# A change to a kernel

A Trainium2 kernel in raw Bass. Each change is traced through the code before it is run; then its result is given, and at the end why.

## The inputs

From the reference program:

~~~python
kernel_name = 'mk_xattn_ffn_d1_seqx_r8_8a40aa'
~~~

The reference program's inputs, by name, type and shape:

~~~text
x: float32 [4, 256, 128]
ctx_768: float32 [4, 256, 96]
L0_xattn_q_w: float32 [128, 128]
L0_xattn_q_b: float32 [128]
L0_xattn_kv_w: float32 [96, 256]
L0_xattn_kv_b: float32 [256]
L0_xattn_proj_w: float32 [128, 128]
L0_xattn_proj_b: float32 [128]
L0_ffn_ln1_w: float32 [128]
L0_ffn_ln2_w: float32 [128]
L0_ffn_Wq: float32 [128, 128]
L0_ffn_bq: float32 [128]
L0_ffn_Wk: float32 [128, 32]
L0_ffn_bk: float32 [32]
L0_ffn_Wv: float32 [128, 32]
L0_ffn_bv: float32 [32]
L0_ffn_qn_w: float32 [8]
L0_ffn_kn_w: float32 [8]
L0_ffn_Wg: float32 [8, 8]
L0_ffn_bg: float32 [8]
L0_ffn_Wo: float32 [128, 128]
L0_ffn_bo: float32 [128]
L0_ffn_Wr: float32 [128, 8]
L0_ffn_br: float32 [8]
L0_ffn_W1: float32 [8, 128, 512]
L0_ffn_b1: float32 [8, 512]
L0_ffn_W2: float32 [8, 256, 128]
L0_ffn_b2: float32 [8, 128]
~~~

## The kernel

This version passes the check below. Parts that the changes do not touch are left out, as marked.

~~~python
import numpy as np
import concourse.bass as bass
from concourse import mybir
from contextlib import ExitStack
B, T, C = 4, 256, 128
CD = 96
H, HD = 16, 8
G = 4
E, HID = 8, 256
P = 128
TT = T // P
NT = B * TT
QKV = C + 2 * G * HD
NPART = 3
ROWS = NPART * NPART * HD
KROWS = 96
MROWS = KROWS + 2
RING = 3
# ... lines 19 to 21 left out
HALF = H // 2
BEATS = H // 4 * TT
SCALE = HD ** -0.5
NEWTON = 3
ET = NT + E - 1
SKIP = 1 << 20
# ... lines 28 to 33 stand in the diff
C_QB, C_KB, C_LN1, C_LN2, C_QN, C_KN, C_BG, C_P, C_VB = 0, 1, 2, 3, 4, 5, 6, 7, 8
NCOL = C_VB + 1
N_I, N_BEF = 0, P
NNUM = N_BEF + E * E
R_PB, R_BQKV, R_BO, R_BR = 0, C, C + QKV, 2 * C + QKV
NROW = R_BR + E
def transformer(nc, x, ctxT, cols, rows, wq, wk, wv, wp, wqkv, wg, wo, wr, w1, w2, ident, tri, rope,
# ... lines 41 to 45 left out
    with ctx:
        NE = 2 * B
        def sb(name, shape, dt=fp32):
            return ctx.enter_context(nc.sbuf_tensor(name, shape, dt))
        def ps(name, cols):
            return ctx.enter_context(nc.psum_tensor(name, [P, cols], fp32))
        def sem(name):
            return ctx.enter_context(nc.semaphore(name))
        X = sb("X", [P, NT, C])
        CT = sb("CT", [CD, B * T])
        COL = sb("COL", [P, NCOL])
        ROW = sb("ROW", [P, NROW])
        WQ, WK, WV = sb("WQ", [C, C]), sb("WK", [CD, C]), sb("WV", [CD, C])
# ... lines 59 to 62 left out
        ID = sb("ID", [P, P])
        IDB = sb("IDB", [P, P], bf16)
        TRI = sb("TRI", [P, P])
# ... lines 66 to 68 left out
        NEGHALF = sb("NEGHALF", [P, 64])
# ... lines 70 to 72 left out
        NUM = sb("NUM", [P, NNUM])
        BEFB = sb("BEFB", [P, P], bf16)
        PARTB = sb("PARTB", [P, P], bf16)
        ONEB = sb("ONEB", [P, P], bf16)
# ... lines 77 to 79 left out
        VBT = sb("VBT", [C, P])
# ... lines 81 to 84 left out
        MV1 = sb("MV1", [P, NT, 2])
        ST = sb("ST", [P, NT, 6])
        SM1 = sb("SM1", [P, NT])
        XN = sb("XN", [P, NT, C])
        XNT = [sb(f"XNT{i}", [C, T]) for i in range(2)]
        QKF = [sb(f"QKF{i}", [P, 2, T]) for i in range(2)]
        R1 = [sb(f"R1{i}", [P, 2, T]) for i in range(2)]
        PT = [sb(f"PT{i}", [P, NPART, 2, T], bf16) for i in range(2)]
        QA = [sb(f"QA{i}", [P, H, T], bf16) for i in range(RING)]
        KA = [sb(f"KA{i}", [P, H, T], bf16) for i in range(RING)]
        VA = [sb(f"VA{i}", [P, TT, H, 32]) for i in range(B)]
        VB = [sb(f"VB{i}", [P, TT, G, 32]) for i in range(B)]
# ... lines 97 to 140 left out
        BASEB = sb("BASEB", [P, E], bf16)
# ... lines 142 to 144 left out
        NROOM = H * T // 2 // HROW
        HOMES = [words(A[e % RING]) for e, A in ((NE - 3, KA), (NE - 3, QA), (NE - 2, KA))]
        WJ = [VA[i][:, :, :, :].rearrange("p k h c -> p (k h c)")[:, 0:W1C] for i in range(WRING)]
        HJ = [sb(f"HJ{i}", [C, P]) for i in range(2)]
# ... lines 149 to 154 stand in the diff
        MX = [MXX[:, 512 * i:512 * i + 512] for i in range(2)]
        O = ps("O", 512)
# ... lines 157 to 171 stand in the diff
        va_zero = sem("va_zero")
        dve_step = sem("dve_step")
# ... lines 174 to 185 left out
        rstd1 = sem("rstd1")
        xn = sem("xn")
        xn_t = sem("xn_t")
        xnt = sem("xnt")
        qk_ps = sem("qk_ps")
        v_ps = sem("v_ps")
        va = sem("va")
# ... lines 193 to 200 stand in the diff
        k_out = [sem(f"k_out{c}") for c in range(NPART)]
        q_stacked = [sem(f"q_stacked{i}") for i in range(RING)]
        k_stacked = [sem(f"k_stacked{i}") for i in range(RING)]
# ... lines 204 to 285 left out
        def attention_at(now, behind=0.0):
# ... lines 287 to 297 left out
        def half_done(now, behind=0.0):
# ... lines 299 to 308 left out
        def routing(now, lag=0):
# ... lines 310 to 314 left out
        def rows_of(j, lo, hi):
            first = HROW * (j % NROOM)
# ... lines 317 to 337 left out
        def load_keys(queue, e, c):
            nk, k_e = (H, k_rows[e]) if e < B else (G, k2_rows[e - B])
            queue.wait_ge(k_out[c], 16 * (e + 1))
            queue.dma_start(KA[e % RING][c:ROWS:NPART, 0:nk, :].rearrange("p h t -> p (h t)"),
                            k_e[c].rearrange("i (d h) t -> (i d) (h t)", h=nk)).then_inc(k_stacked[e % RING], 16)
        @block.sync
        def _(sp):
            sp.dma_start(X[:, 0:TT, :], x[:, 0:TT, :]).then_inc(ld["x0"], 16)
            sp.dma_start(CT[:, 0:T], ctxT[:, 0:T]).then_inc(ld["ctx0"], 16)
            sp.dma_start(WK[:, :], wk).then_inc(ld["wk"], 16)
            sp.dma_start(COL[:, :], cols).then_inc(ld["cols"], 16)
            sp.dma_start(X[:, TT:NT, :], x[:, TT:NT, :]).then_inc(ld["x1"], 16)
            sp.dma_start(CT[:, T:B * T], ctxT[:, T:B * T]).then_inc(ld["ctx"], 16)
            sp.dma_start(WV[:, :], wv).then_inc(ld["wv"], 16)
            def ones_rows(i):
                sp.wait_ge(padded_k[i], 1)
                sp.wait_ge(padded_q[i], 1)
                sp.dma_start(KA[i][KROWS:MROWS, :, :].rearrange("p h t -> p (h t)").bitcast(fp32),
                             ones_row.broadcast_to([MROWS - KROWS, H * T // 2])).then_inc(ld["pad"], 16)
            def heads_of_k(e):
                return H if e < B else G
            def k_store(e, c):
                nk, k_e = heads_of_k(e), k_rows[e] if e < B else k2_rows[e - B]
                sp.dma_start(k_e[c].rearrange("i p t -> p i t"),
                             PT[e % 2][0:nk * HD, c, 1, None, :].broadcast_to([nk * HD, NPART, T])).then_inc(k_out[c], 16)
            def q_store(e, c):
                sp.dma_start(q_rows[e, c], PT[e % 2][:, c, 0, :]).then_inc(q_out[c], 16)
            def q_load(e, c):
                n = NPART * HD
                sp.wait_ge(q_out[c], 16 * (e + 1))
# ... lines 368 to 373 stand in the diff
                    q_store(e, c)
                    k_store(e, c)
            def stacks_in(e):
                if e >= RING:
                    sp.wait_ge(scores, halves_before(e - RING + 1, 0))
                for c in range(NPART):
# ... lines 380 to 397 left out
            for c, ready in enumerate((part1, part2, part3)):
                sp.wait_ge(ready, 1)
                k_store(0, c)
# ... lines 401 to 408 stand in the diff
            stack(1)
            ones_rows(2)
# ... lines 411 to 417 left out
            sp.dma_start(REV[:, :], revs.broadcast_to([P, E])).then_inc(ld["rev"], 16)
            sp.dma_start(NUM[:, :], numbers.broadcast_to([P, NNUM])).then_inc(ld["num"], 16)
            expert_weights(0)
            def fill_rooms(lo, hi):
                sp.wait_ge(fill_ready, FILLS // 2)
                sp.dma_start(rooms[lo * P:hi * P].rearrange("(p a k) c -> p a (k c)", p=P, k=FILLS),
                             FILL[:, None, :, :].rearrange("p a k c -> p a (k c)")
                             .broadcast_to([P, (hi - lo) // FILLS, FILLS * HROW])).then_inc(filled, 16)
# ... lines 426 to 436 left out
            sp.wait_ge(k_stacked[4 % RING], 16 * NPART * ring_uses(4))
# ... lines 438 to 465 left out
        def _(pool):
            n = [0]
            def link(ins):
                n[0] += 1
                ins.then_inc(pool_step, 1)
                pool.wait_ge(pool_step, n[0])
# ... lines 472 to 479 stand in the diff
                    last = pool.memset(words(A)[:, n * i:n * i + n], 0.0)
                last.then_inc(cleared, 1)
            def zero_values(V_, nh):
                link(pool.memset(V_[:, :, :, :], 0.0))
                v = V_[:, :, :, :].rearrange("p k (r s j) c -> p (k r) s j c", s=2, j=nh // 4)
                for s in range(2):
                    pool.memset(v[:, :, s, :, 16 + s:17 + s], 1.0).then_inc(va_zero, 1)
            def ln1_rstd(lo, hi):
                pool.wait_ge(mv1, hi // TT)
                rsqrt(SM1[:, lo:hi], MV1[:, lo:hi, 1], hi - lo, 1.0, 1e-5).then_inc(rstd1, (hi - lo) // TT)
            def split_rest(e):
                pool.wait_ge(part1, 2 * e + 2)
                pool.tensor_tensor(R1[e % 2][:, :, :], QKF[e % 2][:, :, :], PT[e % 2][:, 0, :, :],
                                   ALU.subtract).then_inc(rest1, 2)
            def split_last(e):
                pool.wait_ge(rest1, 2 * e + 2)
# ... lines 496 to 501 stand in the diff
            pool.wait_ge(ld["cols"], 16)
# ... lines 503 to 518 stand in the diff
            pool.tensor_scalar(BGH[:, :], COL[:, C_BG:C_BG + 1], 0.5, None, ALU.mult).then_inc(cst, 1)
            def causal_masks():
                pool.wait_ge(ld["tri"], 16)
                for j in range(4):
                    pool.tensor_copy(TRIB[:, j, :], TRI[:, :]).then_inc(cst, 1)
            def projected_bias(b):
                pool.wait_ge(pbv, 1)
                pool.tensor_tensor(XB[:, TT * b:TT * b + TT, :], X[:, TT * b:TT * b + TT, :],
                                   PBV[:, None, :].broadcast_to([P, TT, C]), ALU.add).then_inc(xb_ready, 1)
            def empty_rows(i):
# ... lines 529 to 542 stand in the diff
                pool.tensor_tensor(SM2[:, 2:4, t0:t0 + TT], SM2[:, 0:2, t0:t0 + TT],
                                   NEGHALF[:, 0:2 * TT].rearrange("p (a t) -> p a t", a=2), ALU.pow).then_inc(rstd2, 1)
            def normed_residual(b, t):
                pool.wait_ge(rstd2, b + 1)
                link(pool.tensor_scalar(Z[:, t, :], X1[:, TT * b + t, :], MV2[:, TT * b + t, 0:1],
                                        SM2[:, 2, TT * b + t:TT * b + t + 1], ALU.subtract, ALU.mult))
# ... lines 549 to 599 left out
            for now in TIMES:
# ... lines 601 to 627 left out
                if b is not None:
                    pool.wait_ge(xp, b + 1)
# ... lines 630 to 641 stand in the diff
                    causal_masks()
                    for b in range(B):
                        zero_values(VB[b], G)
                if now == 9:
                    routing_constants()
# ... lines 647 to 653 stand in the diff
                    for t in range(TT * b, TT * b + TT):
                        pool.indirect_dma_start(rooms, bass.IndirectOffsetOnAxis(PLACE[:, t:t + 1], 0),
# ... lines 656 to 660 left out
                    .then_inc(scattered, 16)
        @block.scalar
# ... lines 663 to 670 stand in the diff
                        act.wait_ge(q_out[c], 16 * (e - 1))
                        act.wait_ge(k_out[c], 16 * (e - 1))
                act.wait_ge(qkf, 2 * e + 2)
                act.activation(PT[e % 2][:, 0, :, :], QKF[e % 2][:, :, :], ACT.Copy).then_inc(part1, 2)
            def split_second(e):
                act.wait_ge(rest1, 2 * e + 2)
                act.activation(PT[e % 2][:, 1, :, :], R1[e % 2][:, :, :], ACT.Copy).then_inc(part2, 2)
            def first_part(a, n):
                act.wait_ge(qkf, n)
                act.activation(PT[0][:, 0, a, :], QKF[0][:, a, :], ACT.Copy).then_inc(part1, 1)
            def second_part(a, n):
                act.wait_ge(rest1, n)
                act.activation(PT[0][:, 1, a, :], R1[0][:, a, :], ACT.Copy).then_inc(part2, 1)
# ... lines 684 to 702 stand in the diff
                        V_[:, :, s, :, :], ACT.Copy)
                last.then_inc(va, 1)
# ... lines 705 to 707 left out
            def copy_expert(n):
# ... lines 709 to 713 left out
                act.activation(WJ[n % WRING][:, :], W1[:, :, :].rearrange("p e f -> p (e f)")
                               [:, bass.ds(expert * W1C, W1C)], ACT.Copy).then_inc(wj, 1)
# ... lines 716 to 730 left out
            def qkf_free(e):
                if e >= 2:
# ... lines 733 to 766 stand in the diff
                    e, hf = half
# ... lines 768 to 770 left out
                    act.activation(MTS[:, hf, :], MTB[0:2 * TT * HALF, 0:P], ACT.Copy).then_inc(mts, 1)
# ... lines 772 to 787 left out
                if b is not None:
# ... lines 789 to 791 left out
                    act.activation(OS[:, :], O[:, :], ACT.Copy).then_inc(o_sb, 1)
                b = at("ont", now)
                if b is not None:
# ... lines 795 to 800 left out
                    act.activation(ONT[:, :], MS[:, 0:T], ACT.Copy).then_inc(ont, 1)
                b = at("ht", now)
                if b is not None:
# ... lines 804 to 806 left out
                    act.activation(HT[:, :], MS[:, 0:T], ACT.Copy, scale=COL[:, C_LN1:C_LN1 + 1]).then_inc(ht, 1)
# ... lines 808 to 814 stand in the diff
                    act.activation(QKF[e % 2][0:G * HD, 1, :], MT[0:G * HD, T:2 * T], ACT.Copy,
                                   scale=COL[0:G * HD, C_KN:C_KN + 1]).then_inc(qkf, 2)
                    split_first(e)
                b = at("part2", now)
                if b is not None:
                    split_second(b + B)
                b = at("tanh", now)
                if b is not None:
# ... lines 823 to 826 left out
                    act.activation(TH[:, :], MS[:, 0:T], ACT.Tanh, bias=BGH[:, :], scale=0.5).then_inc(th, 1)
# ... lines 828 to 837 left out
                if b is not None:
# ... lines 839 to 841 left out
                    act.activation(XPT[:, :], MS[:, 0:T], ACT.Copy,
                                   scale=COL[:, C_LN2:C_LN2 + 1]).then_inc(xpt, 1)
                b = at("h2", now)
                if b is not None:
                    act.wait_ge(rstd3, b + 1)
                    for t in range(TT):
# ... lines 848 to 856 stand in the diff
                    expert_step(int(s))
        @block.vector
        def _(dve):
            n = [0]
            def link(ins):
                n[0] += 1
                ins.then_inc(dve_step, 1)
                dve.wait_ge(dve_step, n[0])
# ... lines 865 to 871 left out
            def maxima(e, k):
                heads, q, w = bank_of(e, k)
                g = banks_before(e) + k
                if k in (0, nbanks(e) // 2) and e:
                    dve.wait_ge(mhl, 2 * e - 1 + (k > 0))
                dve.wait_ge(mx_scores, g + 1)
                dve.tensor_reduce(out=NEGM[:, q, heads[0]:heads[-1] + 1],
                                  in_=MX[g % 2][:, 0:len(heads) * w].rearrange("p (h t) -> p h t", t=w),
                                  axis=AX.X, op=ALU.max, negate=True).then_inc(mx_taken, 1)
            def minus_maxima(e, half):
# ... lines 882 to 886 left out
                dve.tensor_tensor(MHL[:, half, 1, :, :], m, MHL[:, half, 0, :, :], ALU.subtract).then_inc(mhl, 1)
            def rest_part(a, n):
                dve.wait_ge(part1, n)
                dve.tensor_tensor(R1[0][:, a, :], QKF[0][:, a, :], PT[0][:, 0, a, :], ALU.subtract).then_inc(rest1, 1)
            def last_part(a, n):
                dve.wait_ge(rest1, n)
                dve.wait_ge(part2, n)
                dve.tensor_tensor(PT[0][:, 2, a, :], R1[0][:, a, :], PT[0][:, 1, a, :], ALU.subtract).then_inc(part3, 1)
# ... lines 895 to 909 left out
            def tiles_of_experts():
# ... lines 911 to 928 left out
                dve.tensor_scalar(ROWI[:, :], ROWJ[0:1, :], float(E * ROOM - 1), None, ALU.min).then_inc(rows_of_tiles, 1)
                dve.tensor_copy(EJI[:, :], EJ[0:1, :]).then_inc(experts_of, 1)
            def expert_step(s):
                if has_tile(s + 1):
# ... lines 933 to 936 left out
                    dve.tensor_scalar(HJ[n % 2][:, :], TRJ, COL[:, C_LN2:C_LN2 + 1], None, ALU.mult).then_inc(hj, 1)
# ... lines 938 to 951 left out
                if has_tile(s - 1):
                    n = s - 1
                    dve.wait_ge(y_ps, n + 1)
                    dve.tensor_tensor(rows_of(n, C, 2 * C), Y, rows_of(n, C, 2 * C), ALU.add).then_inc(done, 1)
            def ln1_stats(b):
                t0 = TT * b
                statistics(X[:, t0:t0 + TT, :], ST[:, t0:t0 + TT, :], MV1[:, t0:t0 + TT, :]).then_inc(mv1, 1)
            def ln1(b):
                dve.wait_ge(rstd1, b + 1)
                for t in range(TT * b, TT * b + TT):
# ... lines 962 to 969 stand in the diff
            ln1_stats(1)
            last_part(1, 1)
            ln1_stats(2)
# ... lines 973 to 988 stand in the diff
                    if b:
                        dve.wait_ge(on_t, b)
                    v = MS[:, :].rearrange("p (a c) -> p a c", c=32)
                    link(dve.reciprocal(RC[:, :, :], v[:, :, 16:18]))
                    dve.tensor_tensor(ON[:, :, :].rearrange("p a (s c) -> p a s c", s=2),
                                      v[:, :, 0:16].rearrange("p a (s c) -> p a s c", s=2),
                                      RC[:, :, :, None].broadcast_to([P, 16, 2, HD]), ALU.mult).then_inc(on, 1)
                b = at("x1", now)
                if b is not None:
# ... lines 998 to 1000 left out
                    dve.tensor_tensor(X1[:, t0:t0 + TT, :], MS[:, 0:T].rearrange("p (t c) -> p t c", t=TT),
                                      XB[:, t0:t0 + TT, :], ALU.add).then_inc(x1, 1)
# ... lines 1003 to 1007 left out
                    dve.tensor_tensor(SM2[:, 1, t0:t0 + TT], SM2[:, 1, t0:t0 + TT], var, ALU.add).then_inc(mv2, 1)
# ... lines 1009 to 1044 left out
                if b is not None:
# ... lines 1046 to 1053 left out
                    dve.tensor_tensor(QN[:, :, C:C + G * HD].rearrange("p t (c h) -> p t c h", c=HD),
                                      ROT[:, :, :, H:NH2],
                                      rq_[:, :, None, H:NH2].broadcast_to([P, TT, HD, G]), ALU.mult).then_inc(qn, 1)
# ... lines 1057 to 1064 left out
                if b is not None:
# ... lines 1066 to 1072 left out
                    dve.scalar_tensor_tensor(XP[:, :, :], MS[:, 0:T].rearrange("p (t c) -> p t c", t=TT), 0.5,
                                             ZB[:, TT * b:TT * b + TT, :], ALU.mult, ALU.add).then_inc(xp, 1)
                b = at("lg", now)
                if b is not None:
# ... lines 1077 to 1082 left out
                    link(dve.tensor_reduce(out=MXL[:, 0, :], in_=LG[:, :, :], axis=AX.X, op=ALU.max))
                    link(dve.tensor_tensor(EQ[:, :, :], LG[:, :, :],
                                           MXL[:, 0, :, None].broadcast_to([P, TT, E]), ALU.is_equal))
                    dve.wait_ge(ld["rev"], 16)
                    link(dve.tensor_tensor(EQ[:, :, :], EQ[:, :, :],
                                           REV[:, None, :].broadcast_to([P, TT, E]), ALU.mult))
# ... lines 1089 to 1095 stand in the diff
                b = at("place", now)
                if b is not None:
# ... lines 1098 to 1106 left out
        def _(pe):
            last_reader = {"MS": None, "MT": None}
            def take(bank, reader, count):
                if last_reader[bank]:
                    pe.wait_ge(*last_reader[bank])
# ... lines 1112 to 1114 left out
            def mm(out_, lhsT, rhs, start=True, stop=True, **kw):
                return nc.tensor.matmul(out_, lhsT, rhs, start=start, stop=stop, **kw)
            def transposes(done, src, w=C):
                for t in range(TT):
                    last = nc.tensor.transpose(MS[:, P * t:P * t + P], src[:, t, :], ID[:, :])
                last.then_inc(done, 1)
            def score_beat(e, i):
                u, kt = i // 2, i % 2
                g = BEATS * e + i
                if i % (BEATS // 2) == 0:
# ... lines 1125 to 1131 stand in the diff
                    h = 4 * u + 2 * half
                    if n >= SRING:
                        pe.wait_ge(probs, n - SRING + 1)
                    s_ = S[n % SRING]
                    if e < B:
                        for j in range(2):
                            last = mm(s_[:, T * j:T * j + T], ka[0:P, h + j, P * kt:P * kt + P], qa[0:P, h + j, :])
                    elif kt == 0:
                        last = mm(s_, ka[0:P, u, 0:P], qa[0:P, h:h + 2, :])
                    else:
                        last = mm(s_, ka[0:P, u, P:T], qa[0:P, 4 * u:4 * u + 4, P:T])
                    last.then_inc(scores, 1)
# ... lines 1144 to 1154 stand in the diff
                causal = e >= B
                for slot, h in enumerate(heads):
                    last = mm(m[:, w * slot:w * slot + w], qa[0:KROWS, h, P * q:P * q + P],
                              ka[0:KROWS, h if e < B else h // 4, 0:w],
# ... lines 1159 to 1165 stand in the diff
                last.then_inc(mx_scores, 1)
            def pv_beat(e, i):
                u, kt = i // 2, i % 2
                g = BEATS * e + i
# ... lines 1170 to 1176 stand in the diff
                        pe.wait_ge(o_sb, e)
# ... lines 1178 to 1182 left out
                for j in range(4):
                    V_ = VA[e][:, kt, 4 * u + j, :] if e < B else VB[e - B][:, kt, u, :]
                    last = mm(O[32 * j:32 * j + 32, T * r + q0:T * r + q0 + w], V_,
                              EX[g % PRING][:, w * j:w * j + w], start=s == 0 and kt == 0, stop=s == 1 and kt == 1,
# ... lines 1187 to 1193 stand in the diff
                    pe.wait_ge(summed, b)
                rank = MT[:, 0:TT * E].rearrange("p (t e) -> p t e", e=E)
                mm(rank, BEFB[:, :], OH[:, TT * b:TT * b + TT, :], stop=False, skip_group_check=True)
                mm(rank, ONEB[:, :], BASEB[:, None, :].broadcast_to([P, TT, E]), start=False, stop=False,
# ... lines 1198 to 1201 left out
                mm(rank[:, 1, :], ONEB[:, :], OH[:, TT * b, :], start=False, skip_group_check=True).then_inc(ranks, 1)
# ... lines 1203 to 1212 left out
            def expert_step(s):
# ... lines 1214 to 1216 left out
                if has_tile(s + 1):
# ... lines 1218 to 1221 left out
                    nc.tensor.transpose(TRJ, rows_of(n, 0, C), ID[:, :]).then_inc(tr_ps, 1)
# ... lines 1223 to 1232 left out
                if has_tile(s - 1):
# ... lines 1234 to 1239 left out
                    for c in range(2):
                        last = mm(Y, AJ[n % 2][:, P * c:P * c + P],
                                  W2F[:, bass.ds(expert[n] * (2 * C) + C * c, C)], start=c == 0, stop=c == 1)
                    last.then_inc(y_ps, 1)
            def filler(n, bank=O):
                for i in range(n):
                    mm(bank[:, :].rearrange("p (a t) -> p a t", t=P), IDB[:, :],
# ... lines 1247 to 1299 stand in the diff
                    pv_beat(*attention_at(now, 2.5))
                    if attention_at(now, 2.5) == (NE - 1, BEATS - 1):
                        filler(4, MX[1])
                half = half_done(now, 0.75)
                if half:
# ... lines 1305 to 1307 left out
                    if e == 0:
                        pe.wait_ge(cst, 2)
# ... lines 1310 to 1395 left out
                if b is not None:
                    if b == 0:
                        pe.wait_ge(ld["wg"], 16)
                    take_misc(th, b + 1)
                    pe.wait_ge(ont, b + 5)
# ... lines 1401 to 1409 stand in the diff
                if b is not None:
                    rank_tokens(b)
                    if b == B - 1:
                        count_tokens()
                        filler(42, MX[1])
# ... lines 1415 to 1423 left out
def layout(x, ctx_768, L0_xattn_q_w, L0_xattn_q_b, L0_xattn_kv_w, L0_xattn_kv_b, L0_xattn_proj_w,
# ... lines 1425 to 1447 left out
    rows = np.concatenate([L0_xattn_proj_b, joint(L0_ffn_bq, L0_ffn_bk, L0_ffn_bv), L0_ffn_bo,
# ... lines 1449 to 1473 left out
def program(nc, shapes):
    aps = [nc.dram_tensor(f"in_{k}", s, d, kind="ExternalInput").ap() for k, s, d in shapes]
    bf16 = mybir.dt.bfloat16
    q_rows = nc.dram_tensor("q_rows", [2 * B, NPART, H * HD, T], bf16, kind="Internal").ap()
    k_rows = nc.dram_tensor("k_rows", [B, NPART, NPART, H * HD, T], bf16, kind="Internal").ap()
# ... lines 1479 to 1490 left out
~~~

## The check

Each version is built for the chip and then run in the instruction-level simulator with its race detector on. The run must end, and the outputs must be finite and agree with the reference within bounds. A version can fail by a data race, a semaphore race, a deadlock, NaN or inf, wrong values, a read of memory that it has not written, or a refusal by the build. The simulator fills memory that was never written with NaN and refuses most reads of bytes that still belong to an earlier tile.

## Change 1, to the kernel above

~~~diff
--- before.py
+++ after.py
@@ -28,6 +28,8 @@
 ROOM = B * T // P
 HROW = 2 * C + 1
 FILLS = 4
+HEAD = 8
+QPAD = NPART * HD * (NPART - 1)
 W1_B = 2 * HID
 W1_R = W1_B + 2 * HID // P
 W1C = W1_R + C
@@ -149,6 +151,8 @@
         SJ = [sb(f"SJ{i}", [P, HID]) for i in range(2)]
         AJ = [sb(f"AJ{i}", [P, HID]) for i in range(2)]
         WARM = sb("WARM", [P, 1])
+        SELQ = sb("SELQ", [P, HALF, QPAD + ROWS], bf16)
+        SELK = sb("SELK", [P, HALF, NPART - 1 + ROWS], bf16)
         SS = ps("S", 512 * SRING)
         S = [SS[:, 512 * i:512 * i + 512] for i in range(SRING)]
         MXX = ps("MXX", 1024)
@@ -157,15 +161,20 @@
         MS = ps("MS", 512)
         MT = ps("MT", 512)
         MTB = MT[:, :].bitcast(bf16)
-        QKB = S + [MT]
+        QKB = [S[0], S[1], O, O]
+        NORMED = [MS[:, 0:T], O[:, 0:T], MS[:, 0:T], MS[:, T:2 * T]]
+        VALUES = [S[0][:, 0:T], S[0][:, T:2 * T], MS[:, 0:T], MS[:, T:2 * T]]
+        PAIRS = [MX[0], MX[1], MS[:, :], O[:, :], S[0], S[1], S[2], MT[:, :]]
         U = S[0:2]
         TRJ = S[2][:, 0:P]
         Y = O[:, 0:C]
         ld = {k: sem(f"ld_{k}") for k in ("x0", "x1", "ctx0", "ctx", "cols", "rows", "id", "wq", "wk", "wv", "wp", "wqkv",
                                           "tri", "rope", "wg", "wo", "wr", "w1", "w2", "rev", "num", "pad")}
         cst = sem("constants_ready")
-        route_cst = sem("route_cst")
-        vbt = sem("vbt")
+        pair_ps = sem("pair_ps")
+        pair_by_act = sem("pair_by_act")
+        pair_by_dve = sem("pair_by_dve")
+        selected = sem("selected")
         vb_ps = sem("vb_ps")
         pbv = sem("pbv")
         xb_ready = sem("xb_ready")
@@ -193,8 +202,6 @@
         vb = sem("vb")
         padded_q = [sem(f"padded_q{i}") for i in range(RING)]
         padded_k = [sem(f"padded_k{i}") for i in range(RING)]
-        neghalf = sem("neghalf")
-        k0_ps = sem("k0_ps")
         qkf = sem("qkf")
         part1, rest1, part2, part3 = sem("part1"), sem("rest1"), sem("part2"), sem("part3")
         q_out = [sem(f"q_out{c}") for c in range(NPART)]
@@ -368,6 +375,18 @@
                 sp.dma_start(QA[e % RING][n * c:n * c + n, :, :].rearrange("p h t -> p (h t)"),
                              q_rows[e, c].rearrange("(d h) t -> d (h t)", h=H)[:, None, :]
                              .broadcast_to([HD, NPART, H * T])).then_inc(q_stacked[e % RING], 16)
+            def later_heads_in():
+                for c in range(NPART):
+                    sp.wait_ge(k_out[c], 16)
+                    sp.dma_start(KA[0][c:ROWS:NPART, HALF:H, :].rearrange("p h t -> p (h t)"),
+                                 k_rows[0, c].rearrange("i (d h) t -> (i d) (h t)", h=H)[:, HALF * T:H * T])\
+                        .then_inc(k_stacked[0], 16)
+                n = NPART * HD
+                for c in range(NPART):
+                    sp.wait_ge(q_out[c], 16)
+                    sp.dma_start(QA[0][n * c:n * c + n, HALF:H, :].rearrange("p h t -> p (h t)"),
+                                 q_rows[0, c].rearrange("(d h) t -> d (h t)", h=H)[:, None, HALF * T:H * T]
+                                 .broadcast_to([HD, NPART, HALF * T])).then_inc(q_stacked[0], 16)
             def parts_out(e):
                 for c, ready in enumerate((part1, part2, part3)):
                     sp.wait_ge(ready, 2 * e + 2)
@@ -401,8 +420,7 @@
             for c, ready in enumerate((part1, part2, part3)):
                 sp.wait_ge(ready, 2)
                 q_store(0, c)
-            for c in range(NPART):
-                q_load(0, c)
+            later_heads_in()
             sp.dma_start(TRI[:, :], tri).then_inc(ld["tri"], 16)
             sp.dma_start(WP[:, :], wp).then_inc(ld["wp"], 16)
             ones_rows(1)
@@ -472,8 +490,7 @@
             def rsqrt(out_, in_, w, mult, eps):
                 link(pool.tensor_scalar(out_, in_, mult, eps, ALU.mult, ALU.add))
                 return pool.tensor_tensor(out_, out_, NEGHALF[:, 0:w], ALU.pow)
-            pool.memset(NEGHALF[:, :], -0.5).then_inc(neghalf, 1)
-            pool.wait_ge(neghalf, 1)
+            link(pool.memset(NEGHALF[:, :], -0.5))
             def clear_padding(A, cleared):
                 n = H * T // 8
                 for i in range(4):
@@ -496,6 +513,11 @@
                 pool.wait_ge(part2, 2 * e + 2)
                 pool.tensor_tensor(PT[e % 2][:, 2, :, :], R1[e % 2][:, :, :], PT[e % 2][:, 1, :, :],
                                    ALU.subtract).then_inc(part3, 2)
+            def ln1(b):
+                for t in range(TT * b, TT * b + TT):
+                    last = pool.tensor_scalar(XN[:, t, :], X[:, t, :], MV1[:, t, 0:1], SM1[:, t:t + 1],
+                                              ALU.subtract, ALU.mult)
+                last.then_inc(xn, 1)
             clear_padding(KA[0], padded_k[0])
             clear_padding(QA[0], padded_q[0])
             ln1_rstd(0, TT)
@@ -503,16 +525,22 @@
             pool.tensor_scalar(QBS[:, :], COL[:, C_QB:C_QB + 1], SCALE, None, ALU.mult).then_inc(cst, 1)
             for b in range(B - 1):
                 zero_values(VA[b], H)
-            ln1_rstd(TT, NT)
+            ln1_rstd(TT, 2 * TT)
             pool.wait_ge(ld["id"], 16)
             pool.tensor_copy(IDB[:, :], ID[:, :]).then_inc(cst, 1)
-            pool.tensor_copy(VBT[:, :], COL[:, C_VB:C_VB + 1].broadcast_to([C, P])).then_inc(vbt, 1)
-            zero_values(VA[3], H)
+            pool.tensor_copy(VBT[:, :], COL[:, C_VB:C_VB + 1].broadcast_to([C, P])).then_inc(cst, 1)
+            ln1_rstd(2 * TT, NT)
+            clear_padding(QA[1], padded_q[1])
+            pool.wait_ge(rstd1, B)
+            pool.wait_ge(xn, 2)
+            ln1(2)
             clear_padding(KA[1], padded_k[1])
             split_rest(1)
             split_last(1)
+            ln1(3)
+            zero_values(VA[3], H)
+            clear_padding(KA[2], padded_k[2])
             split_rest(2)
-            clear_padding(KA[2], padded_k[2])
             split_last(2)
             clear_padding(QA[2], padded_q[2])
             pool.tensor_scalar(QNS[:, :], COL[:, C_QN:C_QN + 1], SCALE, None, ALU.mult).then_inc(cst, 1)
@@ -529,14 +557,14 @@
                 link(pool.memset(FILL[:, 2 * i:2 * i + 2, 0:2 * C], 0.0))
                 pool.memset(FILL[:, 2 * i:2 * i + 2, 2 * C:HROW].bitcast(i32), SKIP).then_inc(fill_ready, 1)
             def routing_constants():
-                pool.tensor_scalar(BEFB[:, :], TRI[:, :], -1.0, 1.0, ALU.mult, ALU.min).then_inc(route_cst, 1)
-                pool.memset(ONEB[:, :], 1.0).then_inc(route_cst, 1)
-                pool.memset(PARTB[:, :], 1.0 / P).then_inc(route_cst, 1)
+                pool.tensor_scalar(BEFB[:, :], TRI[:, :], -1.0, 1.0, ALU.mult, ALU.min).then_inc(cst, 1)
+                pool.memset(ONEB[:, :], 1.0).then_inc(cst, 1)
+                pool.memset(PARTB[:, :], 1.0 / P).then_inc(cst, 1)
                 pool.wait_ge(ld["num"], 16)
-                pool.tensor_scalar(BASEB[:, :], NUM[:, N_I:N_I + E], float(ROOM), None, ALU.mult).then_inc(route_cst, 1)
+                pool.tensor_scalar(BASEB[:, :], NUM[:, N_I:N_I + E], float(ROOM), None, ALU.mult).then_inc(cst, 1)
                 for t in range(NT):
                     pool.tensor_scalar(HR[:, t, 2 * C:HROW].bitcast(i32), COL[:, C_P:C_P + 1], float(P * t), None,
-                                       ALU.add).then_inc(route_cst, 1)
+                                       ALU.add).then_inc(cst, 1)
             def ln2_rstd(b):
                 pool.wait_ge(mv2, b + 1)
                 t0 = TT * b
@@ -630,12 +658,11 @@
                     rms3(b)
                     pool.tensor_tensor(HR[:, TT * b:TT * b + TT, C:2 * C], X1[:, TT * b:TT * b + TT, :],
                                        XP[:, :, :], ALU.add).then_inc(rr, 1)
-                if now == 5.5:
+                if now == 7.5:
                     split_rest(3)
-                if now == 6.75:
                     split_last(3)
-                if now in range(9, 9 + B):
-                    projected_bias(int(now) - 9)
+                if now in range(10, 10 + B):
+                    projected_bias(int(now) - 10)
                 if now in range(13, 13 + FILLS // 2):
                     empty_rows(int(now) - 13)
                 if now == 8:
@@ -647,7 +674,7 @@
                 b = dispatch_at(now)
                 if b is not None:
                     pool.wait_ge(filled, 16 * ROOM)
-                    pool.wait_ge(route_cst, 4 + NT)
+                    pool.wait_ge(cst, 13 + NT)
                     pool.wait_ge(h2, b + 1)
                     pool.wait_ge(rr, b + 1)
                     pool.wait_ge(place, b + 1)
@@ -663,8 +690,8 @@
         def _(act):
             act.dma_start(ID[:, :], ident).then_inc(ld["id"], 16)
             act.dma_start(WQ[:, :], wq).then_inc(ld["wq"], 16)
-            act.wait_ge(neghalf, 1)
-            act.activation(WARM[:, :], NEGHALF[:, 0:1], ACT.Exp)
+            act.wait_ge(ld["id"], 16)
+            act.activation(WARM[:, :], ID[:, 0:1], ACT.Exp)
             def split_first(e):
                 if e >= 2:
                     for c in range(NPART):
@@ -684,19 +711,29 @@
             def normed_columns(b):
                 act.wait_ge(xn_t, b + 1)
                 if b >= 2:
-                    act.wait_ge(qk_ps, b - 1)
-                act.activation(XNT[b % 2][:, :], (MS, O)[b % 2][:, 0:T], ACT.Copy).then_inc(xnt, 1)
+                    act.wait_ge(qk_ps, b)
+                act.activation(XNT[b % 2][:, :], NORMED[b], ACT.Copy).then_inc(xnt, 1)
+            def pair_of_keys(n):
+                act.wait_ge(padded_k[0], 1)
+                act.wait_ge(pair_ps, n + 1)
+                act.activation(KA[0][0:ROWS, 2 * n:2 * n + 2, :].rearrange("p h t -> p (h t)"),
+                               PAIRS[n][0:ROWS, :], ACT.Copy).then_inc(pair_by_act, 1)
+            def pair_of_queries(n):
+                act.wait_ge(padded_q[0], 1)
+                act.wait_ge(pair_ps, HALF // 2 + n + 1)
+                act.activation(QA[0][0:ROWS, 2 * n:2 * n + 2, :].rearrange("p h t -> p (h t)"),
+                               PAIRS[HALF // 2 + n][0:ROWS, :], ACT.Copy).then_inc(pair_by_act, 1)
             def queries_and_keys(b):
                 qkf_free(b)
-                act.wait_ge(qk_ps, b + 1)
+                act.wait_ge(qk_ps, b + 2)
                 act.activation(QKF[b % 2][:, 0, :], QKB[b][:, 0:T], ACT.Identity,
                                bias=QBS[:, :], scale=SCALE)
                 act.activation(QKF[b % 2][:, 1, :], QKB[b][:, T:2 * T], ACT.Identity,
                                bias=COL[:, C_KB:C_KB + 1]).then_inc(qkf, 2)
             def values(b):
-                act.wait_ge(v_ps, b + 1)
+                act.wait_ge(v_ps, max(b + 1, 2))
                 act.wait_ge(va_zero, 2 * b + 2)
-                V_ = (MX[0], MX[1], MS[:, :], O[:, :])[b][:, 0:T].rearrange("p (k s j c) -> p k s j c", s=2, j=4, c=HD)
+                V_ = VALUES[b].rearrange("p (k s j c) -> p k s j c", s=2, j=4, c=HD)
                 for s in range(2):
                     last = act.activation(
                         VA[b][:, :, :, 8 * s:8 * s + 8].rearrange("p t (r s j) c -> p (t r) s j c", s=2, j=4)[:, :, s, :, :],
@@ -733,34 +770,28 @@
                     act.wait_ge(rest1, 2 * e - 2)
                     act.wait_ge(part1, 2 * e - 2)
             act.wait_ge(ld["cols"], 16)
-            act.wait_ge(k0_ps, 1)
+            act.wait_ge(qk_ps, 1)
             act.activation(QKF[0][:, 1, :], MX[0][:, 0:T], ACT.Identity, bias=COL[:, C_KB:C_KB + 1]).then_inc(qkf, 1)
             first_part(1, 1)
             normed_columns(0)
             second_part(1, 1)
-            act.wait_ge(qk_ps, 1)
+            act.wait_ge(qk_ps, 2)
             act.wait_ge(cst, 1)
             act.activation(QKF[0][:, 0, :], QKB[0][:, 0:T], ACT.Identity, bias=QBS[:, :], scale=SCALE).then_inc(qkf, 1)
             first_part(0, 2)
             second_part(0, 2)
-            act.wait_ge(padded_k[0], 1)
-            for c in range(NPART):
-                load_keys(act, 0, c)
+            for n in range(HALF // 2):
+                pair_of_keys(n)
+            pair_of_queries(1)
+            normed_columns(1)
+            queries_and_keys(1)
+            split_first(1)
+            pair_of_queries(3)
+            act.dma_start(ROW[:, :], rows.broadcast_to([P, NROW])).then_inc(ld["rows"], 16)
+            split_second(1)
             values(0)
             values(1)
-            normed_columns(1)
             normed_columns(2)
-            queries_and_keys(1)
-            split_first(1)
-            act.dma_start(ROW[:, :], rows.broadcast_to([P, NROW])).then_inc(ld["rows"], 16)
-            normed_columns(3)
-            split_second(1)
-            values(2)
-            values(3)
-            queries_and_keys(2)
-            split_first(2)
-            split_second(2)
-            queries_and_keys(3)
             for now in TIMES:
                 half = half_done(now, 1)
                 if half:
@@ -808,7 +839,7 @@
                 b = at("qkf", now)
                 if b is not None:
                     e = b + B
-                    act.wait_ge(cst, 4)
+                    act.wait_ge(cst, 5)
                     qkf_free(e)
                     act.wait_ge(qn_t, b + 1)
                     act.activation(QKF[e % 2][:, 0, :], MT[:, 0:T], ACT.Copy, scale=QNS[:, :])
@@ -848,9 +879,20 @@
                         last = act.activation(HR[:, TT * b + t, 0:C], XP[:, t, :], ACT.Copy, scale=SS3[:, 1, t:t + 1])
                     last.then_inc(h2, 1)
                 if now == 5.25:
+                    queries_and_keys(2)
+                    split_first(2)
+                    normed_columns(3)
+                if now == 6.25:
+                    split_second(2)
+                if now == 7:
+                    queries_and_keys(3)
                     split_first(3)
-                if now == 6.5:
+                if now == 7.75:
+                    values(2)
+                if now == 8.25:
                     split_second(3)
+                if now == 8.75:
+                    values(3)
                 if routing(now):
                     act.activation(WARM[:, :], COL[:, C_QB:C_QB + 1], ACT.Sigmoid)
                 for s in expert_steps(now):
@@ -962,8 +1004,24 @@
                     last = dve.tensor_scalar(XN[:, t, :], X[:, t, :], MV1[:, t, 0:1], SM1[:, t:t + 1],
                                              ALU.subtract, ALU.mult)
                 last.then_inc(xn, 1)
+            def pair_of_queries(n):
+                dve.wait_ge(padded_q[0], 1)
+                dve.wait_ge(pair_ps, HALF // 2 + n + 1)
+                dve.tensor_copy(QA[0][0:ROWS, 2 * n:2 * n + 2, :].rearrange("p h t -> p (h t)"),
+                                PAIRS[HALF // 2 + n][0:ROWS, :]).then_inc(pair_by_dve, 1)
+            def selections():
+                dve.wait_ge(ld["id"], 16)
+                of_head = ID[:, :].rearrange("p (d h) -> p h d", h=H)[:, 0:HALF, :]
+                dve.tensor_copy(SELQ[:, :, QPAD:QPAD + NPART * HD].rearrange("p h (d i) -> p h d i", i=NPART),
+                                of_head[:, :, :, None].broadcast_to([P, HALF, HD, NPART])).then_inc(selected, 1)
+                dve.tensor_copy(SELK[:, :, NPART - 1:NPART - 1 + ROWS].rearrange("p h (i d c) -> p h i d c", d=HD, c=NPART)
+                                [:, :, :, :, 0],
+                                of_head[:, :, None, :].broadcast_to([P, HALF, NPART, HD])).then_inc(selected, 1)
+            link(dve.memset(SELQ[:, :, :].rearrange("p h r -> p (h r)").bitcast(fp32), 0.0))
+            link(dve.memset(SELK[:, :, :].rearrange("p h r -> p (h r)").bitcast(fp32), 0.0))
             dve.wait_ge(ld["x0"], 16)
             ln1_stats(0)
+            selections()
             ln1(0)
             rest_part(1, 1)
             dve.wait_ge(ld["x1"], 16)
@@ -973,16 +1031,19 @@
             rest_part(0, 2)
             ln1_stats(3)
             last_part(0, 2)
-            for b in range(1, B):
-                ln1(b)
-            dve.memset(QA[1][P // 2:P, :, :].rearrange("p h t -> p (h t)").bitcast(fp32), 0.0).then_inc(padded_q[1], 1)
+            ln1(1)
+            pair_of_queries(0)
+            pair_of_queries(2)
+            for k in range(HEAD):
+                maxima(0, k)
             for now in TIMES:
                 half = half_done(now)
                 if half:
                     minus_maxima(*half)
                 e, banks = banks_at(now)
                 for kk in banks:
-                    maxima(e, kk)
+                    if e or kk >= HEAD:
+                        maxima(e, kk)
                 b = at("on", now)
                 if b is not None:
                     dve.wait_ge(o_t, b + 1)
@@ -1089,7 +1150,7 @@
                     link(dve.tensor_reduce(out=MXL[:, 1, :], in_=EQ[:, :, :], axis=AX.X, op=ALU.max))
                     dve.tensor_tensor(OH[:, TT * b:TT * b + TT, :], REV[:, None, :].broadcast_to([P, TT, E]),
                                       MXL[:, 1, :, None].broadcast_to([P, TT, E]), ALU.is_equal).then_inc(oh, 1)
-                if now == 5.5:
+                if now == 9.75:
                     dve.wait_ge(vb_ps, 1)
                     dve.wait_ge(ld["rows"], 16)
                     dve.tensor_tensor(PBV[:, :], MS[:, 0:C], ROW[:, R_PB:R_PB + C], ALU.add).then_inc(pbv, 1)
@@ -1125,7 +1186,8 @@
                     pe.wait_ge(m_rows[e % RING][i // (BEATS // 2)], 16 * ring_uses(e))
                 if (e, i) == (0, 0):
                     pe.wait_ge(ld["pad"], 16 * RING)
-                    pe.wait_ge(qkf, 2 * B)
+                    pe.wait_ge(va, 2)
+                    pe.wait_ge(qkf, 4)
                 qa, ka = QA[e % RING], KA[e % RING]
                 for half in range(halves(e, i)):
                     n = halves_before(e, i) + half
@@ -1144,11 +1206,14 @@
             def max_bank(e, k):
                 heads, q, w = bank_of(e, k)
                 g = banks_before(e) + k
-                if k == 0:
+                if k == (0 if e else HEAD):
                     pe.wait_ge(q_stacked[e % RING], 16 * NPART * ring_uses(e))
                     pe.wait_ge(k_stacked[e % RING], 16 * NPART * ring_uses(e))
-                    if e == 0:
-                        pe.wait_ge(va, 2)
+                if e == 0 and k < HEAD:
+                    pair = heads[0] // 2
+                    pe.wait_ge(pair_by_act, HALF // 2 + pair // 2 + 1 if pair % 2 else pair + 1)
+                    if pair % 2 == 0:
+                        pe.wait_ge(pair_by_dve, pair // 2 + 1)
                 if g >= 2:
                     pe.wait_ge(mx_taken, g - 1)
                 qa, ka, m = QA[e % RING], KA[e % RING], MX[g % 2]
@@ -1159,7 +1224,7 @@
                               stop=not causal, skip_group_check=causal, start=not causal or slot == 0)
                 if causal:
                     if e == B and k == 0:
-                        pe.wait_ge(cst, 8)
+                        pe.wait_ge(cst, 9)
                     nh = len(heads)
                     last = mm(m[:, 0:nh * w].rearrange("p (h t) -> p h t", t=w)[:, :, w - P:w], IDB[:, :],
                               TRIB[:, 0:nh, :], start=False, skip_group_check=True)
@@ -1170,7 +1235,8 @@
                 r, s = u // 2, u % 2
                 if i == 0:
                     if e < B:
-                        pe.wait_ge(va, B)
+                        pe.wait_ge(va, e + 1)
+                        pe.wait_ge(qkf, 2 * B)
                     else:
                         pe.wait_ge(vb, 2 * (e - B + 1))
                     if e:
@@ -1187,7 +1253,7 @@
                               tile_position=(0, 32 * j), skip_group_check=True)
                 last.then_inc(pv, 1)
             def rank_tokens(b):
-                pe.wait_ge(route_cst, 4)
+                pe.wait_ge(cst, 13)
                 take("MT", place, b + 1)
                 pe.wait_ge(oh, b + 1)
                 if b:
@@ -1247,53 +1313,74 @@
                        IDB[:, None, :].broadcast_to([P, 4, P]))
             def normed_columns(b):
                 pe.wait_ge(xn, b + 1)
-                if b >= 2:
-                    pe.wait_ge(xnt, b - 1)
                 for t in range(TT):
-                    last = nc.tensor.transpose((MS, O)[b % 2][:, P * t:P * t + P], XN[:, TT * b + t, :], ID[:, :])
+                    last = nc.tensor.transpose(NORMED[b][:, P * t:P * t + P], XN[:, TT * b + t, :], ID[:, :])
                 last.then_inc(xn_t, 1)
+            def keys(b):
+                mm(QKB[b][:, T:2 * T], WK[:, :], CT[:, T * b:T * b + T])
             def queries(b):
                 pe.wait_ge(xnt, b + 1)
                 mm(QKB[b][:, 0:T], WQ[:, :], XNT[b % 2][:, :]).then_inc(qk_ps, 1)
             def values(b):
-                if b >= 2:
-                    pe.wait_ge(xnt, b + 1)
                 for t in range(TT):
-                    last = mm((MX[0], MX[1], MS, O)[b][:, C * t:C * t + C], CT[:, T * b + P * t:T * b + P * t + P], WV[:, :])
+                    last = mm(VALUES[b][:, C * t:C * t + C], CT[:, T * b + P * t:T * b + P * t + P], WV[:, :])
                 last.then_inc(v_ps, 1)
+            def pair_of_keys(n):
+                for j in range(2):
+                    for c in range(NPART):
+                        pe.wait_ge((part1, part2, part3)[c], 1)
+                        last = mm(PAIRS[n][0:ROWS, T * j:T * j + T],
+                                  SELK[:, 2 * n + j, NPART - 1 - c:NPART - 1 - c + ROWS], PT[0][:, c, 1, :],
+                                  start=c == 0, stop=c == NPART - 1)
+                last.then_inc(pair_ps, 1)
+            def pair_of_queries(n):
+                for j in range(2):
+                    for c in range(NPART):
+                        pe.wait_ge((part1, part2, part3)[c], 2)
+                        first = QPAD - NPART * HD * c
+                        last = mm(PAIRS[HALF // 2 + n][0:ROWS, T * j:T * j + T],
+                                  SELQ[:, 2 * n + j, first:first + ROWS], PT[0][:, c, 0, :],
+                                  start=c == 0, stop=c == NPART - 1)
+                last.then_inc(pair_ps, 1)
             pe.wait_ge(ld["wk"], 16)
             pe.wait_ge(ld["ctx0"], 16)
-            mm(MX[0][:, 0:T], WK[:, :], CT[:, 0:T]).then_inc(k0_ps, 1)
+            mm(MX[0][:, 0:T], WK[:, :], CT[:, 0:T]).then_inc(qk_ps, 1)
             pe.wait_ge(ld["id"], 16)
             normed_columns(0)
             pe.wait_ge(ld["wq"], 16)
             queries(0)
+            pe.wait_ge(selected, 2)
+            for n in range(HALF // 2):
+                pair_of_keys(n)
+            pe.wait_ge(qkf, 2)
+            for n in range(3):
+                pair_of_queries(n)
+            pe.wait_ge(pair_by_act, 4)
+            normed_columns(1)
+            max_bank(0, 0)
             pe.wait_ge(ld["ctx"], 16)
-            for b in range(1, B):
-                mm(QKB[b][:, T:2 * T], WK[:, :], CT[:, T * b:T * b + T])
+            pe.wait_ge(pair_by_act, 5)
+            keys(1)
+            max_bank(0, 1)
+            queries(1)
+            max_bank(0, 2)
+            pair_of_queries(3)
+            max_bank(0, 3)
             pe.wait_ge(ld["wv"], 16)
-            pe.wait_ge(qkf, 1)
             values(0)
+            max_bank(0, 4)
+            max_bank(0, 5)
             values(1)
-            normed_columns(1)
+            max_bank(0, 6)
             normed_columns(2)
-            queries(1)
-            queries(2)
-            normed_columns(3)
-            values(2)
-            queries(3)
-            values(3)
-            last_reader["MS"] = (va, 3)
-            last_reader["MT"] = (qkf, 2 * B)
+            max_bank(0, 7)
+            last_reader["MS"] = (va, 4)
+            last_reader["MT"] = (pair_by_act, 6)
             for now in TIMES:
-                if now == 2:
-                    pe.wait_ge(cst, 2)
-                    pe.wait_ge(va, 4)
                 e, banks = banks_at(now)
                 for kk in banks:
-                    max_bank(e, kk)
-                    if e == 0 and now >= 2:
-                        filler(1)
+                    if e or kk >= HEAD:
+                        max_bank(e, kk)
                 if attention_at(now):
                     score_beat(*attention_at(now))
                 if attention_at(now, 2.5):
@@ -1401,9 +1488,26 @@
                     mm(MS[:, 0:T], WG[:, :], ONT[:, :]).then_inc(gate_ps, 1)
                     if b == B - 1:
                         filler(5, MX[1])
-                if now == 5.25:
+                if now == 4.75:
+                    pe.wait_ge(xnt, 2)
+                    keys(2)
+                if now == 5:
+                    queries(2)
+                if now == 5.5:
+                    normed_columns(3)
+                if now == 6:
+                    pe.wait_ge(qkf, 6)
+                    keys(3)
+                if now == 6.5:
+                    queries(3)
+                if now == 7:
+                    values(2)
+                if now == 8:
+                    pe.wait_ge(va, 3)
+                    values(3)
+                if now == 9.25:
                     take_misc(pbv, 1)
-                    pe.wait_ge(vbt, 1)
+                    pe.wait_ge(cst, 3)
                     pe.wait_ge(ld["wp"], 16)
                     mm(MS[:, 0:C], VBT[:, :], WP[:, :]).then_inc(vb_ps, 1)
                 b = at("rank", now)
~~~

### Trace

1. Hunks in order.
 - Constants HEAD=8, QPAD=48. New SBUF tiles SELQ [128,8,120] and SELK [128,8,74] in bf16.
 - PSUM maps QKB, NORMED, VALUES and PAIRS. `route_cst`, `vbt`, `neghalf` and `k0_ps` go; `pair_ps`, `pair_by_act`, `pair_by_dve` and `selected` come.
 - sync: `later_heads_in` loads only heads 8–15 of entry 0.
 - pool: `ln1(2)`, `ln1(3)`, clearing of QA[1], the VBT and routing constants on `cst`, later `split_*(3)` and bias times.
 - act: WARM reads ID; pair copies; batches 2 and 3, except `normed_columns(2)`, move into the time loop.
 - dve: selections, two query pairs, the first eight maxima.
 - PE: pair matmuls, eight early max banks, late projections, new waits.

2. Selection algebra. The old key load puts part c, repeat i, dim d at row 24i+3d+c. SELK holds ones at column 2+24i+3d, and the slice starts at 2-c, so row r matches at r=24i+3d+c. For c=2 the slice is 0:72 and for c=0 it is 2:74, inside 74. Queries need row 24c+3d+i; ones sit at 48+3d+i and the slice starts at 48-24c, which gives r=24c+3d+i. The last slice ends at 120. `of_head` picks partition 16d+h for heads 0–7. The layouts agree.

3. Who writes SELQ and SELK? Two linked memsets cover 960 and 592 bf16 elements, both whole fp32 words, then two copies each raise `selected`. PE waits for 2. The three parts land on disjoint rows, with zeros elsewhere, so each fp32 sum is exact and goes to bf16 unchanged.

4. `cst` count on pool: QBS 1, IDB 2, VBT 3, QNS 4, BGH 5, masks 9, routing 13, HR 13+NT. The waits changed are 4→5, 8→9, 13, 13+NT and VBT at 3. All agree, and masks at now 8 precede routing at 9.

5. `qk_ps`: early key 1, then queries(b) gives b+2. act waits `b + 2`; XNT reuse waits `qk_ps, b`, which is queries(b-2). Both right. `rstd1`: 1+1+2=4, matching `pool.wait_ge(rstd1, B)`. `xn`: dve makes 1 and 2, pool waits for 2 and makes 3 and 4.

6. PSUM reuse in the prologue.
 - MX[0] held the early key; PE waits `part1` ≥1, which act raises after its copy.
 - MS held NORMED[0]; `queries(0)` waited `xnt` 1.
 - S[0] held queries(0); PE waits `qkf` 2.
 - O as PAIRS[3] is followed by NORMED[1] after `pair_by_act` 4.
 - S[1] as PAIRS[5] is followed by keys(1) after 5.
 - S[0] as PAIRS[4] is read by dve, and max_bank(0,0) waited `pair_by_dve` 1 before values(0).
 - S[2] is read by dve; a pair-2 bank waits for 2.
 - VALUES[0] and [1] share S[0], and act waits `max(b + 1, 2)`, so no read meets the second write.
 - score_beat(0,0) waits `va` 2 and `qkf` 4.
 The Trainium skill warns that reads and writes of one bank × quadrant collide; these waits cover it.

7. Late batches. keys(2) into O follows `xnt` 2. normed_columns(3) into MS follows queries(2), which waited `xnt` 3. keys(3) into O waits `qkf` 6. values(2) into MS follows queries(3), which waited `xnt` 4. values(3) waits `va` 3. The next MS user waits `(va, 4)`, MT waits `(pair_by_act, 6)`, and pv into O waits `qkf` 8. Every reader is covered.

8. PT[0] now has PE readers. `split_first(2)` overwrites it; act has passed `pair_of_queries(3)`, which waits `pair_ps` 8, so PE's reads are over. The old DMA waits on q_out and k_out remain. R1[0] is safe through the same chain.

9. KA[0] and QA[0] padding. The removed act line `act.wait_ge(padded_k[0], 1)` guarded the load; the pair copies carry their own wait. On sync, `later_heads_in` stands after a wait for `part1` 2, which follows act's `cst` 1, raised by pool after both clears. The DMAs give 48 to each stacked semaphore, matching max_bank at k==HEAD.

10. Deadlock in the prologue? PE's max_bank with pair 3 needs `pair_by_act` 6. act reaches it after queries_and_keys(1), which needs queries(1), issued before max_bank 2; pair_of_queries(3) precedes max_bank 3. dve's early maxima follow its two pair copies, which need `pair_ps` 7, issued before any max bank. Pool's ln1(2) needs dve's ln1(1), which precedes them. No cycle.

11. Deadlock through padding? score_beat(0,0) waits `ld["pad"]` 48, hence ones_rows(2), hence `padded_q[2]`. Pool clears QA[2] after split_last(2), which needs `part2` 6 from act at now 6.25, behind act's normed_columns(3), which needs PE's at now 5.5. So the first score has to stand after now 5.5 on PE, and act's first exponential after its 6.25 entry. `attention_at` is left out, so the start time cannot be fixed. The printed hints (half rows of the maxima produced in the loop, old fillers from now 2 on, late pieces through 8.75) fit a later start but do not prove it.

12. pv(0,0) waits `qkf` 8, raised by act at now 7 after PE's queries(3) at 6.5; with the 2.5 lag it stands later than the first score, so step 11's bound is the stricter one. Pool's split_last(3) at 7.5 waits for act at 8.25, whose own wait is for split_rest(3), already issued.

13. Smaller checks. Operands of selection matmuls are bf16 and the slices element-aligned; the outputs fill one bank at most. SBUF growth is 1920+1184 bytes per partition; the total cannot be formed. WARM reads ID after its DMA wait. The bias product moves to 9.25, its add to 9.75, and pool's use to 10.

14. Every count and bank reuse that is visible closes. The riskiest new access is the sharing of MS and O by the late batches, closed by `pe.wait_ge(qkf, 6)`, `pe.wait_ge(va, 3)` and the `xnt` waits inside queries. The remaining doubt is a hang through step 11, which rests on left-out timing. A pass is expected.

Verdict before the run: it passes the check (chance of passing: 64 in 100).

### Result

The version passed the check.

## Why change 1 passed

A near version failed with a data race:

~~~text
PsumBankConflict: PSUM bank conflict (core 0): PE WRITE(S) and the earlier Activation READ(S) both use PSUM bank 0, partitions 0-31, and nothing orders them: the earlier instruction is Activation instruction #23 and engine PE is only synchronized with Activation instructions through #20.
Prior Instruction I-1115 : ACT Activation out=[dt.float32@VA0_set+136:[[1024, 128], [256, 4], [32, 4], [1, 8]]] in=[dt.float32@S_set+32:[[1536, 128], [64, 4], [1, 32]], 0, 1, 0] func=ActivationFunctionType.Copy  update:S[va]++1
[cut]
~~~

From that version to this one:

~~~diff
--- before.py
+++ after.py
@@ -732,5 +732,5 @@
                                bias=COL[:, C_KB:C_KB + 1]).then_inc(qkf, 2)
             def values(b):
-                act.wait_ge(v_ps, b + 1)
+                act.wait_ge(v_ps, max(b + 1, 2))
                 act.wait_ge(va_zero, 2 * b + 2)
                 V_ = VALUES[b].rearrange("p (k s j c) -> p k s j c", s=2, j=4, c=HD)
@@ -789,6 +789,6 @@
             pair_of_queries(3)
             act.dma_start(ROW[:, :], rows.broadcast_to([P, NROW])).then_inc(ld["rows"], 16)
+            split_second(1)
             values(0)
-            split_second(1)
             values(1)
             normed_columns(2)
@@ -1504,5 +1504,5 @@
                     values(2)
                 if now == 8:
-                    pe.wait_ge(xnt, 4)
+                    pe.wait_ge(va, 3)
                     values(3)
                 if now == 9.25:
~~~

The tightest place is the shared value bank: `VALUES = [S[0][:, 0:T], S[0][:, T:2 * T], MS[:, 0:T], MS[:, T:2 * T]]` puts batches 0 and 1 in one PSUM bank. Disjoint columns do not help; the PSUM page counts collisions per bank and quadrant.

In the near version ScalarE waited `v_ps, b + 1`, so `values(0)` could read S[0] after the first batch while TensorE wrote the second. The message fits. The Activation reads `S_set+32` in bank 0, writes `VA0_set+136` and raises `va`, which makes it the second half of `values(0)`. PE is synchronized only through #20, while the read is #23. The PE write is likely `values(1)`; the message does not name it.

Here `act.wait_ge(v_ps, max(b + 1, 2))` holds ScalarE until both batches are written. The next PE writer of S[0], the first score, waits `va` 2.

MS has the same shape later. In the near version TensorE waited only `xnt` 4 before `values(3)`, which does not cover ScalarE's read of `values(2)`. Now `pe.wait_ge(va, 3)` does. That second conflict was not run separately.

On a chip. No chip run of this version is shown, and a pass in the simulator leaves that open.

The trace in hindsight. The forecast was right. Step 6 decided it: it named S[0] as shared by two value batches and closed it with `max(b + 1, 2)`. Step 7 closed the MS twin with `va` 3. The doubt left open in step 11, a hang through `padded_q[2]` and the left-out `attention_at`, is settled by the pass under the simulator only. That step rested on left-out timing, and the pair order of step 10 on the left-out `bank_of`.

To carry over. When a change places two matmul outputs in halves of one PSUM bank, check that the reader of the first waits for the writer of the second, or that the second writer waits for the first reader.
